# A change to a kernel

A Trainium2 kernel in Tile for eight cores. Each change is traced through the code before it is run; then its result is given, and at the end why.

## The inputs

From the reference program:

~~~python
kernel_name = 'mk_seq_preln_d1_jaxref_r4_83dd5b'
~~~

The reference program's inputs, by name, type and shape, before any split over the cores:

~~~text
L0_attn_hidden_states: bfloat16 [2, 1024, 512]
L0_attn_Wq: bfloat16 [512, 2048]
L0_attn_Wk: bfloat16 [512, 512]
L0_attn_Wv: bfloat16 [512, 512]
L0_attn_Wo: bfloat16 [2048, 512]
L0_attn_bo: bfloat16 [512]
L0_ffn_weight: bfloat16 [512, 512]
L0_ffn_scale: bfloat16 [512]
L0_ffn_expert_masks: bfloat16 [32, 512, 512]
L0_ffn_router_w: bfloat16 [32, 512]
~~~

## The kernel

This version passes the check below. Lines that stand in the diff are not repeated here, as marked.

~~~python
import math
import numpy as np
import ml_dtypes
from concourse import bass, mybir
from concourse.masks import make_identity
BF = mybir.dt.bfloat16
F32 = mybir.dt.float32
F16 = mybir.dt.float16
U32 = mybir.dt.uint32
A = mybir.AluOpType
AF = mybir.ActivationFunctionType
AX = mybir.AxisListType
# ... lines 13 to 19 stand in the diff
        "L0_attn_Wk": (None, ("core_b", "hbm")),
        "L0_attn_Wv": (None, ("core_b", "hbm")),
        "L0_ffn_weight": (("core_b", "hbm"), None),
        "L0_ffn_scale": (("core_b", "hbm"),),
        "L0_ffn_expert_masks": (None, ("core_b", "hbm"), None),
    }
def _split3(a):
    bf = ml_dtypes.bfloat16
    a = a.astype(np.float64)
    p = []
    for _ in range(3):
        v = a.astype(np.float32).astype(bf)
        p.append(v)
        a = a - v.astype(np.float64)
    return p
def _consts():
    bf = ml_dtypes.bfloat16
    inv = 1.0 / 10000.0 ** (np.arange(0, DH, 2, dtype=np.float32) / DH)
    fr = np.arange(T, dtype=np.float32)[:, None] * inv[None, :].astype(np.float32)
# ... lines 39 to 80 stand in the diff
    out = outs[0]
    cs_np, lk_np, rq_np, mats_np = _consts()
    cs_d = nc.inline_tensor(cs_np, name="rope_cs")
    lk_d = nc.inline_tensor(lk_np, name="alibi_l")
    rq_d = nc.inline_tensor(rq_np, name="alibi_r")
    mats_d = nc.inline_tensor(mats_np, name="mats")
    pid = nc.partition_id()
# ... lines 88 to 93 stand in the diff
        work = es.enter_context(tc.sbuf_pool(name="work", bufs=2))
        ps = es.enter_context(tc.psum_pool(name="ps", bufs=2))
        xt4 = [work.tile([128, 4, 512], BF, name=f"xt{i}", tag=t, bufs=1) for i, t in ((0, "P"), (1, "PT"))]
        xt = [xt4[i // 4][:, i % 4, :] for i in range(8)]
        wk = const.tile([128, 4, 128], BF, name="wk")
        wq = work.tile([128, 4, 512], BF, name="wq", tag="wq", bufs=1)
# ... lines 100 to 112 stand in the diff
            for i in range(lo, hi):
                nc.sync.dma_start(out=xt[i], in_=x[bass.ds(bidx, 1), 128 * i:128 * (i + 1), :].rearrange("b t d -> (b t) d"))
        load_x(0, 4)
        nc.scalar.dma_start(out=wk[:], in_=ins["L0_attn_Wk"].rearrange("(k p) n -> p k n", p=128))
        nc.scalar.dma_start(out=mats[:], in_=mats_d[:, :])
# ... lines 118 to 126 stand in the diff
        with nc.allow_non_contiguous_dma("tiny"):
            nc.sync.dma_start(out=scl[:], in_=ins["L0_ffn_scale"].rearrange("(p a) -> p a", a=1))
        mt = ins["L0_ffn_expert_masks"].rearrange("e o i -> (e o) i")
        for k in range(4):
            for c in range(2):
                nc.sync.dma_start_transpose(out=W[k][:].rearrange("p e o -> p (e o)")[:, 2048 * c:2048 * (c + 1)].unsqueeze(1),
# ... lines 133 to 142 stand in the diff
        idf = const.tile([128, 128], F32, name="idf")
        nc.gpsimd.tensor_copy(out=idf[:], in_=idn[:])
        idh = const.tile([128, 128], F16, name="idh")
        nc.gpsimd.tensor_copy(out=idh[:], in_=idn[:])
        iof = const.tile([128, E * CAP], F16, name="iof")
        nc.gpsimd.iota(iof[:], pattern=[[1, E * CAP]], base=0, channel_multiplier=0, allow_small_or_imprecise_dtypes=True)
# ... lines 149 to 155 stand in the diff
        nc.gpsimd.memset(m30[:], -30.0)
        rot, tri, ones = mats[:, 0:128], mats[:, 128:256], mats[:, 256:384]
        def ln_stats(src, tag):
            st = work.tile([128, 6], F32, name="st", tag="st" + tag)
            nc.vector.bn_stats(out=st[:], in_=src)
            mv = work.tile([128, 2], F32, name="mv", tag="mv" + tag)
            nc.vector.bn_aggr(out=mv[:], in_=st[:])
            ve = work.tile([128, 2], F32, name="ve", tag="ve" + tag)
            nc.vector.tensor_scalar(out=ve[:, 0:1], in0=mv[:, 1:2], scalar1=EPS, scalar2=None, op0=A.add)
            nc.gpsimd.tensor_tensor(out=ve[:, 1:2], in0=ve[:, 0:1], in1=nhalf[:], op=A.pow)
            return mv, ve
        xT = [work.tile([128, 4, 512], BF, name=f"xT{c}", tag=f"hc{c}", bufs=1) for c in range(2)]
        def ln_tile(i):
            mv, ve = ln_stats(xt[i], "a")
            nb = work.tile([128, 1], F32, name="nb", tag="nb")
# ... lines 171 to 177 stand in the diff
        qT = [[const.tile([128, 512], BF, name=f"qT{h}_{c}") for c in range(2)] for h in range(4)]
# ... lines 179 to 249 stand in the diff
            sc32 = work.tile([128, 1], F32, name="sc32", tag="sc32", bufs=1)
            nc.gpsimd.tensor_copy(out=sc32[:], in_=scl[:])
            neg = work.tile([128, 512], BF, name="neg", tag="qb")
# ... lines 253 to 264 stand in the diff
            rm = work.tile([32, 2], F32, name="rm", tag="rm", bufs=1)
            rc = work.tile([32, 512], F32, name="rcen", tag="xb", bufs=1)
# ... lines 267 to 368 stand in the diff
                            e = 16 * g + 4 * q + j
                            nc.tensor.matmul(py[32 * j:32 * j + 32, q, :], hc[k][:, 32 * e:32 * e + 32], W[k][:, e, :],
                                             start=(k == 0), stop=(k == 3), tile_position=(0, 32 * j))
                if g % 2:
# ... lines 373 to 420 stand in the diff
        qproj(0, 0)
        vproj(0)
        qproj(1, 0)
        unit(0, 0)
        qproj(2, 0)
        unit(0, 1)
        ln_tile(4)
        ln_tile(5)
        qproj(3, 0)
        unit(0, 2)
        ln_tile(6)
        ln_tile(7)
        unit(0, 3)
# ... lines 434 to 455 stand in the diff
~~~

## The check

Each version is built for the chip and then run in the instruction-level simulator with its race detector on. The run must end, and the outputs must be finite and agree with the reference within bounds. A version can fail by a data race, a semaphore race, a deadlock, NaN or inf, wrong values, a read of memory that it has not written, or a refusal by the build. The simulator fills memory that was never written with NaN and refuses most reads of bytes that still belong to an earlier tile. Tile gives a tile its slot at its first write; tiles of one tag take their slots in the order in which the code first writes them, while other ready work may be reordered; a deadlock over slots is found when the kernel is built.

## Change 1, to the kernel above

~~~diff
--- before.py
+++ after.py
@@ -13,7 +13,8 @@
 G8 = [list(range(8))]
 T, D, H, DH, E, CAP = 1024, 512, 16, 128, 32, 32
 EPS = 1e-5
-BIG = 1500.0
+BIG = 2000.0
+MW = 24
 def input_shard_spec():
     return {
         "L0_attn_Wq": (None, ("core_b", "hbm")),
@@ -39,42 +40,37 @@
     fr = np.repeat(fr, 2, axis=-1).T
     cs = np.stack([np.cos(fr), np.sin(fr)], 1).astype(np.float16)
     pos = np.arange(T)
-    lk = np.zeros((9, T), np.float32)
-    for s in range(3):
-        lk[2 * s] = (pos // 256) * 256
-        lk[2 * s + 1] = pos % 256
-        lk[6 + s] = 1.0
-    rq = np.zeros((4, 9, 4, T), np.float32)
+    lk = np.zeros((6, 128), np.float32)
+    lk[0:3] = np.arange(128)
+    lk[3:6] = 1.0
+    rq = np.zeros((4, 6, 4, T), np.float32)
     for g in range(4):
         for h in range(4):
             sl = np.float32(2.0) ** np.float32(-(4 * g + h + 1) * 8.0 / H)
             sp = _split3(np.array([sl]))
             ap = _split3(-(float(sl) * pos))
             for s in range(3):
-                rq[g, 2 * s, h] = np.float32(sp[s][0])
-                rq[g, 2 * s + 1, h] = np.float32(sp[s][0])
-                rq[g, 6 + s, h] = ap[s].astype(np.float32)
+                rq[g, s, h] = np.float32(sp[s][0])
+                rq[g, 3 + s, h] = ap[s].astype(np.float32)
     rot = np.zeros((128, 128), np.float32)
     for k in range(64):
         rot[2 * k + 1, 2 * k] = -1.0
         rot[2 * k, 2 * k + 1] = 1.0
     tri = np.triu(np.ones((128, 128), np.float32), 1)
     mats = np.concatenate([rot, tri, np.ones((128, 128), np.float32)], 1)
-    return cs, lk.astype(bf), rq.reshape(4, 9, 4 * T).astype(bf), mats.astype(bf)
+    return cs, lk.astype(bf), rq.reshape(4, 6, 4 * T).astype(bf), mats.astype(bf)
+PIECES = [(0, 512), (512, 256), (768, 256)]
 def _segments(p):
-    tiles, cur, base = [], [], 0
-    q0 = 512 * p
-    js = list(range(4 * p + 4))
-    for a in range(0, len(js), 2):
-        segs, off = [], 0
-        for j in js[a:a + 2]:
-            qlo = max(q0, 128 * j)
-            n = q0 + 512 - qlo
-            segs.append((j, qlo, n, off))
-            off += n
-        tiles.append((base, off, segs))
-        base += off
-    return tiles, base
+    q0, n = PIECES[p]
+    if p == 0:
+        return [(0, 0, 256, 2, [(2, 256, 256, 0), (3, 384, 128, 256)]),
+                (0, 0, 384, 1, [(1, 128, 384, 0)]),
+                (0, 0, 512, 1, [(0, 0, 512, 0)])]
+    d = q0 // 128
+    tiles = [(0, 0, 256, 2, [(d, q0, 256, 0), (d + 1, q0 + 128, 128, 256)])]
+    for j in range(d - 1, 0, -2):
+        tiles.append((q0 - 128 * j, 128, 256, 2, [(j, q0, 256, 0), (j - 1, q0, 256, 256)]))
+    return tiles
 def kernel(tc, ins, outs):
     nc = tc.nc
     x = ins["L0_attn_hidden_states"]
@@ -88,6 +84,7 @@
     bidx = pid // 4
     gidx = pid % 4
     dom = (pid // 4) * 4
+    dom2 = (pid // 4) * 2
     from contextlib import ExitStack
     with ExitStack() as es:
         const = es.enter_context(tc.sbuf_pool(name="const", bufs=1))
@@ -100,13 +97,16 @@
         wv = const.tile([128, 4, 128], BF, name="wv")
         mats = const.tile([128, 384], BF, name="mats")
         cs = const.tile([128, 2, T], F16, name="cs")
-        lk = const.tile([64, T], BF, name="lk")
-        rq = const.tile([64, 4, T], BF, name="rq")
+        lk = const.tile([128, 128], BF, name="lk")
+        rq = const.tile([128, 4, T], BF, name="rq")
         wgt = const.tile([128, 512], BF, name="wgt")
         scl = const.tile([128, 1], BF, name="scl")
         rw = const.tile([32, 512], BF, name="rw")
         bo = const.tile([128, 512], BF, name="bo")
-        xo = [const.tile([128, 512], BF, name=f"xo{p}") for p in range(2)]
+        FT = [n // 8 for _, n in PIECES]
+        MT = [n // 4 for _, n in PIECES]
+        JT = [n // 128 for _, n in PIECES]
+        xo = [const.tile([MT[p], 512], BF, name=f"xo{p}") for p in range(3)]
         wo = const.tile([128, 16, 512], BF, name="wo")
         W = [const.tile([128, E, 128], BF, name=f"w{k}") for k in range(4)]
         def load_x(lo, hi):
@@ -118,9 +118,9 @@
         nc.scalar.dma_start(out=wq[:], in_=ins["L0_attn_Wq"].rearrange("(k p) n -> p k n", p=128))
         nc.scalar.dma_start(out=cs[:], in_=cs_d[:, :, :])
         nc.scalar.dma_start(out=wv[:], in_=ins["L0_attn_Wv"].rearrange("(k p) n -> p k n", p=128))
-        for r in range(2):
-            nc.sync.dma_start(out=lk[32 * r:32 * r + 9, :], in_=lk_d[:, :])
-            nc.sync.dma_start(out=rq[32 * r:32 * r + 9, :, :].rearrange("k h t -> k (h t)"),
+        for r in range(4):
+            nc.sync.dma_start(out=lk[32 * r:32 * r + 6, :], in_=lk_d[:, :])
+            nc.sync.dma_start(out=rq[32 * r:32 * r + 6, :, :].rearrange("k h t -> k (h t)"),
                               in_=rq_d[bass.ds(gidx, 1), :, :].rearrange("g k n -> (g k) n"))
         load_x(4, 8)
         nc.sync.dma_start(out=wgt[:], in_=ins["L0_ffn_weight"][:, :])
@@ -133,10 +133,10 @@
                                             in_=mt[2048 * c:2048 * (c + 1), 128 * k:128 * (k + 1)])
         nc.sync.dma_start(out=rw[:], in_=ins["L0_ffn_router_w"][:, :])
         nc.sync.dma_start(out=bo[:], in_=ins["L0_attn_bo"][:].unsqueeze(0).to_broadcast([128, 512]))
-        for p in range(2):
+        for p, (q0, n) in enumerate(PIECES):
+            f = FT[p]
             for b in range(2):
-                nc.sync.dma_start(out=xo[p][64 * b:64 * b + 64, :],
-                                  in_=x[b, bass.ds(pid * 64 + 512 * p, 64), :])
+                nc.sync.dma_start(out=xo[p][f * b:f * b + f, :], in_=x[b, bass.ds(pid * f + q0, f), :])
         nc.sync.dma_start(out=wo[:], in_=ins["L0_attn_Wo"].rearrange("(k p) n -> p k n", p=128))
         idn = const.tile([128, 128], BF, name="idn")
         make_identity(nc, idn[:])
@@ -149,7 +149,7 @@
         iop = const.tile([128, 8], F32, name="iop")
         nc.gpsimd.iota(iop[:], pattern=[[128, 8]], base=0, channel_multiplier=1, allow_small_or_imprecise_dtypes=True)
         ioe = const.tile([128, E], F32, name="ioe")
-        nc.gpsimd.iota(ioe[:], pattern=[[1, E]], base=0, channel_multiplier=0, allow_small_or_imprecise_dtypes=True)
+        nc.gpsimd.iota(ioe[:], pattern=[[CAP, E]], base=0, channel_multiplier=0, allow_small_or_imprecise_dtypes=True)
         nhalf = const.tile([128, 1], F32, name="nhalf")
         nc.gpsimd.memset(nhalf[:], -0.5)
         m30 = const.tile([128, 1], F32, name="m30")
@@ -171,7 +171,7 @@
             nc.vector.scalar_tensor_tensor(out=nb[:], in0=mv[:, 0:1], scalar=-1.0, in1=ve[:, 1:2], op0=A.mult, op1=A.mult)
             xn = work.tile([128, 512], BF, name="xn", tag="xn")
             nc.scalar.activation(out=xn[:], in_=xt[i], func=AF.Identity, scale=ve[:, 1:2], bias=nb[:])
-            pt = ps.tile([128, 4, 128], BF, name="pt", tag="m")
+            pt = ps.tile([128, 4, 128], BF, name="pt", tag="m", bufs=1)
             for k in range(4):
                 nc.tensor.transpose(pt[:, k, :], xn[:, 128 * k:128 * (k + 1)], idn[:])
             nc.vector.tensor_copy(out=xT[i // 4][:, :, 128 * (i % 4):128 * (i % 4 + 1)], in_=pt[:])
@@ -179,71 +179,76 @@
         kT = [const.tile([128, 512], BF, name=f"kT{c}") for c in range(2)]
         v1 = [const.tile([128, 130], BF, name=f"v1_{i}") for i in range(8)]
         def proj_rope(dst, w, c):
-            s = ps.tile([128, 1024], F32, name="s", tag="s")
-            for k in range(4):
-                nc.tensor.matmul(s[:, 0:512], w[:, k, :], xT[c][:, k, :], start=(k == 0), stop=(k == 3))
+            s = ps.tile([128, 512], F32, name="s", tag="s", bufs=3)
+            for k in range(4):
+                nc.tensor.matmul(s[:], w[:, k, :], xT[c][:, k, :], start=(k == 0), stop=(k == 3))
             qb = work.tile([128, 512], BF, name="qb", tag="qb")
-            nc.scalar.copy(out=qb[:], in_=s[:, 0:512])
-            nc.tensor.matmul(s[:, 512:1024], rot, qb[:], start=True, stop=True)
+            nc.scalar.copy(out=qb[:], in_=s[:])
+            sr = ps.tile([128, 512], F32, name="sr", tag="s", bufs=3)
+            nc.tensor.matmul(sr[:], rot, qb[:], start=True, stop=True)
             nc.gpsimd.tensor_tensor(out=dst[:], in0=qb[:], in1=cs[:, 0, 512 * c:512 * (c + 1)], op=A.mult)
             t2 = work.tile([128, 512], BF, name="t2", tag="t2")
-            nc.vector.tensor_tensor(out=t2[:], in0=s[:, 512:1024], in1=cs[:, 1, 512 * c:512 * (c + 1)], op=A.mult)
+            nc.vector.tensor_tensor(out=t2[:], in0=sr[:], in1=cs[:, 1, 512 * c:512 * (c + 1)], op=A.mult)
             nc.vector.tensor_tensor(out=dst[:], in0=dst[:], in1=t2[:], op=A.add)
         def vproj(c):
             for i in range(4):
-                pv = ps.tile([128, 512], F32, name="pv", tag="m")
+                pv = ps.tile([128, 512], F32, name="pv", tag="t", bufs=1)
                 for k in range(4):
                     nc.tensor.matmul(pv[:, 0:128], xT[c][:, k, 128 * i:128 * (i + 1)], wv[:, k, :], start=(k == 0), stop=(k == 3))
                 nc.vector.tensor_copy(out=v1[4 * c + i][:, 0:128], in_=pv[:, 0:128])
                 nc.gpsimd.memset(v1[4 * c + i][:, 128:129], 1.0)
+        def window(a, stride, count):
+            return bass.AP(a.tensor, a.offset, [a.ap[0], (stride, count), a.ap[1]])
         def attn_unit(p, h, mine):
-            tiles, ncol = _segments(p)
-            pT = work.tile([128, 3328], BF, name="pT", tag="pT")
+            q0, n = PIECES[p]
+            tiles = _segments(p)
+            pT = work.tile([128, 1920], BF, name="pT", tag="pT")
+            th = work.tile([128, 1920], F32, name="th", tag="th")
             col = {}
-            for ti, (base, n, segs) in enumerate(tiles):
-                s = ps.tile([128, 1024], F32, name="s", tag="s")
-                two = segs[1][3] == 512
-                def alibi(si):
-                    j, qlo, w_, off = segs[si]
-                    r = 32 * si if two else 0
-                    nc.tensor.matmul(s[:, off:off + w_], lk[r:r + 9, 128 * j:128 * (j + 1)], rq[r:r + 9, h, qlo:qlo + w_],
-                                     start=True, stop=False)
-                def qk(si):
-                    j, qlo, w_, off = segs[si]
-                    nc.tensor.matmul(s[:, off:off + w_], kT[j // 4][:, 128 * (j % 4):128 * (j % 4 + 1)],
-                                     qT[h][p][:, qlo - 512 * p:qlo - 512 * p + w_], start=False, stop=True)
-                if two:
-                    alibi(0); alibi(1); qk(0); qk(1)
-                else:
-                    alibi(0); qk(0); alibi(1); qk(1)
-                for j, qlo, w_, off in segs:
-                    col[j] = (base + off, qlo)
-                if ti % 2 == 0:
-                    th = work.tile([128, 2048], F32, name="th", tag="th")
-                    b0 = base
-                nc.scalar.activation(out=th[:, base - b0:base - b0 + n], in_=s[:, 0:n], func=AF.Tanh, scale=1.0 / (30.0 * math.sqrt(DH)))
-                if ti % 2 == 1:
-                    nc.scalar.activation(out=pT[:, b0:base + n], in_=th[:, 0:base + n - b0], func=AF.Exp, scale=30.0, bias=m30[:])
-                    for j, qlo, w_, off in tiles[ti - 1][2] + segs:
-                        if qlo == 128 * j:
-                            cb = col[j][0]
-                            nc.gpsimd.affine_select(out=pT[:, cb:cb + 128], in_=pT[:, cb:cb + 128], pattern=[[1, 128]],
-                                                    compare_op=A.is_ge, fill=0.0, base=0, channel_multiplier=-1)
-            cx = ps.tile([128, 4, 256], F32, name="cx", tag="c", bufs=1)
-            for qt in range(4):
-                nj = 4 * p + qt + 1
-                for j in range(nj):
-                    cb, qlo = col[j]
-                    o = cb + 512 * p + 128 * qt - qlo
-                    nc.tensor.matmul(cx[:, qt, 0:129], pT[:, o:o + 128], v1[j][:, 0:129], start=(j == 0), stop=(j == nj - 1))
-            rc = work.tile([128, 4, 1], F32, name="rc", tag="rc")
-            nc.vector.reciprocal(out=rc[:], in_=cx[:, :, 128:129])
-            cb_ = work.tile([128, 4, 128], BF, name="cbf", tag="cbf")
-            nc.vector.tensor_tensor(out=cb_[:], in0=cx[:, :, 0:128], in1=rc[:].to_broadcast([128, 4, 128]), op=A.mult)
-            pt = ps.tile([128, 4, 128], BF, name="pt2", tag="m")
-            for qt in range(4):
-                nc.tensor.transpose(pt[:, qt, :], cb_[:, qt, :], idn[:])
-            nc.vector.tensor_copy(out=mine[:], in_=pt[:].rearrange("p a b -> p (a b)").rearrange("p (s t) -> p s t", t=64))
+            base = 0
+            for t0 in range(0, len(tiles), 2):
+                group = [(tiles[i], 32 * (i % 4), ps.tile([128, 512], F32, name="s", tag="s", bufs=3))
+                         for i in range(t0, min(t0 + 2, len(tiles)))]
+                for (rel, stride, win, cnt, segs), r, s in group:
+                    a = rq[r:r + 6, h, rel:rel + win]
+                    nc.tensor.matmul(s[:, 0:win * cnt], lk[r:r + 6, :], window(a, stride, cnt) if cnt > 1 else a, start=True, stop=False,
+                                     tile_position=(r, 0))
+                for (rel, stride, win, cnt, segs), r, s in group:
+                    for j, qlo, w_, off in segs:
+                        c = qlo // 512
+                        nc.tensor.matmul(s[:, off:off + w_], kT[j // 4][:, 128 * (j % 4):128 * (j % 4 + 1)],
+                                         qT[h][c][:, qlo - 512 * c:qlo - 512 * c + w_], start=False, stop=True)
+                for (rel, stride, win, cnt, segs), r, s in group:
+                    w_ = segs[-1][2] + segs[-1][3]
+                    nc.scalar.activation(out=th[:, base:base + w_], in_=s[:, 0:w_], func=AF.Tanh, scale=1.0 / (30.0 * math.sqrt(DH)))
+                    for j, qlo, w1, off in segs:
+                        col[j] = (base + off, qlo)
+                    base += w_
+            cut = 0
+            nc.scalar.activation(out=pT[:, cut:base], in_=th[:, cut:base], func=AF.Exp, scale=30.0, bias=m30[:])
+            for j in range(q0 // 128, (q0 + n) // 128):
+                cb = col[j][0]
+                nc.gpsimd.affine_select(out=pT[:, cb:cb + 128], in_=pT[:, cb:cb + 128], pattern=[[1, 128]],
+                                        compare_op=A.is_ge, fill=0.0, base=0, channel_multiplier=-1)
+            for half in range(n // 256):
+                cx = ps.tile([128, 2, 256], F32, name="cx", tag="c", bufs=2)
+                for qt in range(2):
+                    qs = q0 + 256 * half + 128 * qt
+                    js = sorted((j for j in col if 128 * j <= qs), reverse=False)
+                    for j in js:
+                        cb, qlo = col[j]
+                        o = cb + qs - qlo
+                        nc.tensor.matmul(cx[:, qt, 0:129], pT[:, o:o + 128], v1[j][:, 0:129], start=(j == js[0]), stop=(j == js[-1]))
+                rc = work.tile([128, 2, 1], F32, name="rc", tag="rc")
+                nc.vector.reciprocal(out=rc[:], in_=cx[:, :, 128:129])
+                cb_ = work.tile([128, 2, 128], BF, name="cbf", tag="cbf")
+                nc.vector.tensor_tensor(out=cb_[:], in0=cx[:, :, 0:128], in1=rc[:].to_broadcast([128, 2, 128]), op=A.mult)
+                pt = ps.tile([128, 2, 128], BF, name="pt2", tag="m", bufs=1)
+                for qt in range(2):
+                    nc.tensor.transpose(pt[:, qt, :], cb_[:, qt, :], idn[:])
+                ns = 256 // FT[p]
+                nc.vector.tensor_copy(out=mine[:, ns * half:ns * (half + 1), :],
+                                      in_=pt[:].rearrange("p a b -> p (a b)").rearrange("p (s t) -> p s t", t=FT[p]))
         wqT = const.tile([128, 4, 128], BF, name="wqT")
         def ffn_weights():
             pos = work.tile([128, 512], BF, name="pos", tag="xn")
@@ -253,12 +258,12 @@
             nc.vector.tensor_scalar(out=pos[:], in0=wgt[:], scalar1=0.25, scalar2=sc32[:], op0=A.is_gt, op1=A.mult)
             nc.vector.tensor_scalar(out=neg[:], in0=wgt[:], scalar1=-0.25, scalar2=sc32[:], op0=A.is_lt, op1=A.mult)
             nc.vector.tensor_tensor(out=wgt[:], in0=pos[:], in1=neg[:], op=A.subtract)
-            pt = ps.tile([128, 4, 128], BF, name="pt3", tag="m")
+            pt = ps.tile([128, 4, 128], BF, name="pt3", tag="m", bufs=1)
             for k in range(4):
                 nc.tensor.transpose(pt[:, k, :], wgt[:, 128 * k:128 * (k + 1)], idn[:])
             nc.vector.tensor_copy(out=wqT[:], in_=pt[:])
-        def ffn_mask(k, c):
-            nc.vector.tensor_tensor(out=W[k][:, 8 * c:8 * c + 8, :], in0=W[k][:, 8 * c:8 * c + 8, :],
+        def ffn_mask(k, c, eng=nc.vector):
+            eng.tensor_tensor(out=W[k][:, 8 * c:8 * c + 8, :], in0=W[k][:, 8 * c:8 * c + 8, :],
                                     in1=wqT[:, k, :].unsqueeze(1).to_broadcast([128, 8, 128]), op=A.mult)
         rwT = const.tile([128, 4, 32], F32, name="rwT")
         def router_weights():
@@ -267,102 +272,118 @@
             nc.vector.tensor_reduce(out=rm[:, 0:1], in_=rw[:], axis=AX.X, op=A.add)
             nc.vector.tensor_scalar(out=rm[:, 1:2], in0=rm[:, 0:1], scalar1=1.0 / D, scalar2=None, op0=A.mult)
             nc.vector.tensor_scalar(out=rc[:], in0=rw[:], scalar1=rm[:, 1:2], scalar2=None, op0=A.subtract)
-            pt = ps.tile([128, 4, 32], F32, name="pt4", tag="m")
+            pt = ps.tile([128, 4, 32], F32, name="pt4", tag="m", bufs=1)
             for k in range(4):
                 nc.tensor.transpose(pt[:, k, :], rc[:, 128 * k:128 * (k + 1)], idf[0:32, 0:32])
             nc.vector.tensor_copy(out=rwT[:], in_=pt[:])
-        def post(p, everyh):
-            px = ps.tile([128, 512], F32, name="px", tag="m")
-            for h in range(4):
-                for r in range(4):
-                    for b in range(2):
-                        nc.tensor.matmul(px[64 * b:64 * b + 64, :], everyh[h][:, 4 * b + r, :], wo[:, 4 * r + h, :],
-                                         start=(r == 0 and h == 0), stop=(r == 3 and h == 3), tile_position=(0, 64 * b))
-            xb = work.tile([128, 512], F32, name="xb", tag="xb", bufs=1)
-            nc.gpsimd.tensor_tensor(out=xb[:], in0=xo[p][:], in1=bo[:], op=A.add)
-            x1 = xb
-            nc.vector.tensor_tensor(out=x1[:], in0=px[:], in1=xb[:], op=A.add)
-            ht = work.tile([128, 4, 128], F32, name="ht", tag="ht", bufs=1)
-            pt = ps.tile([128, 4, 128], F32, name="pt5", tag="m")
-            for k in range(4):
-                nc.tensor.transpose(pt[:, k, :], x1[:, 128 * k:128 * (k + 1)], idf[:])
+        px = {}
+        def wo_acc(p, h):
+            f = FT[p]
+            if h == 0:
+                px[p] = ps.tile([128, 512], F32, name="px", tag="px", bufs=1)
+            for r in range(4):
+                for b in range(2):
+                    nc.tensor.matmul(px[p][f * b:f * b + f, :], everyh[p][h][:, 4 * b + r, :], wo[:, 4 * r + h, :],
+                                     start=(r == 0 and h == 0), stop=(r == 3 and h == 3), tile_position=(0, f * b))
+        def post(p):
+            m = MT[p]
+            x1 = work.tile([m, 512], F32, name="xb", tag="xb", bufs=1)
+            nc.gpsimd.tensor_tensor(out=x1[:], in0=xo[p][:], in1=bo[0:m, :], op=A.add)
+            nc.vector.tensor_tensor(out=x1[:], in0=px[p][0:m, :], in1=x1[:], op=A.add)
+            ht = work.tile([128, 4, m], F32, name="ht", tag="ht", bufs=1)
+            pt = ps.tile([128, 4, m], F32, name="pt5", tag="t", bufs=1)
+            for k in range(4):
+                nc.tensor.transpose(pt[:, k, :], x1[:, 128 * k:128 * (k + 1)], idf[0:m, 0:m])
             nc.scalar.copy(out=ht[:], in_=pt[:])
-            pl = ps.tile([128, 512], F32, name="pl", tag="m")
+            pl = ps.tile([m, 512], F32, name="pl", tag="t", bufs=1)
             for k in range(4):
                 nc.tensor.matmul(pl[:, 0:32], ht[:, k, :], rwT[:, k, :], start=(k == 0), stop=(k == 3))
-            mv, ve = ln_stats(x1[:], "b")
-            hp = work.tile([128, 512], BF, name="hp", tag="hp")
+            st = work.tile([m, 6], F32, name="stb", tag="stb")
+            nc.vector.bn_stats(out=st[:], in_=x1[:])
+            mv = work.tile([m, 2], F32, name="mvb", tag="mvb")
+            nc.vector.bn_aggr(out=mv[:], in_=st[:])
+            ve = work.tile([m, 2], F32, name="veb", tag="veb")
+            nc.vector.tensor_scalar(out=ve[:, 0:1], in0=mv[:, 1:2], scalar1=EPS, scalar2=None, op0=A.add)
+            nc.gpsimd.tensor_tensor(out=ve[:, 1:2], in0=ve[:, 0:1], in1=nhalf[0:m, :], op=A.pow)
+            hp = work.tile([m, 512], BF, name="hp", tag="hp")
             nc.vector.tensor_scalar(out=hp[:], in0=x1[:], scalar1=mv[:, 0:1], scalar2=ve[:, 1:2], op0=A.subtract, op1=A.mult)
             exchange(ev2[p], hp, repeat="R p f -> S p R f")
-            meta = work.tile([128, 8], F32, name="meta", tag="meta")
+            meta = work.tile([m, MW], F32, name="meta", tag="meta")
             nc.vector.memset(meta[:], 0.0)
-            mx = work.tile([128, 8], F32, name="mx", tag="mx")
-            ix = work.tile([128, 8], U32, name="ix", tag="ix")
+            mx = work.tile([m, 8], F32, name="mx", tag="mx")
+            ix = work.tile([m, 8], U32, name="ix", tag="ix")
             nc.vector.max_with_indices(out_max=mx[:], out_indices=ix[:], in_=pl[:, 0:32])
-            nm = work.tile([128, 1], F32, name="nm", tag="nm")
+            nm = work.tile([m, 1], F32, name="nm", tag="nm")
             nc.vector.scalar_tensor_tensor(out=nm[:], in0=mx[:, 0:1], scalar=-1.0, in1=ve[:, 1:2], op0=A.mult, op1=A.mult)
-            ex = work.tile([128, 32], F32, name="ex", tag="ex")
-            sm = work.tile([128, 1], F32, name="sm", tag="sm")
+            ex = work.tile([m, 32], F32, name="ex", tag="ex")
+            sm = work.tile([m, 1], F32, name="sm", tag="sm")
             nc.scalar.activation(out=ex[:], in_=pl[:, 0:32], func=AF.Exp, scale=ve[:, 1:2], bias=nm[:], accum_out=sm[:])
-            nc.vector.tensor_copy(out=meta[:, 1:2], in_=ix[:, 0:1])
+            nc.vector.tensor_scalar(out=meta[:, 1:2], in0=ix[:, 0:1], scalar1=float(CAP), scalar2=None, op0=A.mult)
+            nc.vector.tensor_scalar(out=meta[:, 8:24].bitcast(BF), in0=ioe[0:m, :], scalar1=meta[:, 1:2], scalar2=None, op0=A.is_equal)
             nc.vector.reciprocal(out=meta[:, 2:3], in_=ve[:, 1:2])
             nc.vector.tensor_copy(out=meta[:, 3:4], in_=mv[:, 0:1])
             nc.vector.reciprocal(out=meta[:, 0:1], in_=sm[:])
             exchange(evm[p], meta, repeat="R p f -> S p R f")
-        def moe(p, ev):
-            hbt = work.tile([128, 4, 512], BF, name="hbt", tag="wq", bufs=1)
-            nc.vector.tensor_copy(out=hbt[:], in_=ev[:, bass.ds(dom, 4), :])
-            pr = work.tile([128, 4, 8], F32, name="pr", tag="pr", bufs=1)
-            nc.vector.tensor_copy(out=pr[:], in_=evm[p][:, bass.ds(dom, 4), :])
-            meta = [pr[:, j, :] for j in range(4)]
-            hb = [hbt[:, j, :] for j in range(4)]
-            oh = work.tile([128, 4, 32], BF, name="oh", tag="oh")
-            for j in range(4):
-                nc.vector.tensor_scalar(out=oh[:, j, :], in0=ioe[:], scalar1=meta[j][:, 1:2], scalar2=None, op0=A.is_equal)
-            pk = ps.tile([128, 512], F32, name="pk", tag="m")
-            for j in range(4):
+        def own_slots(p, dst, ev, eng):
+            m, jt = MT[p], JT[p]
+            if m == 128:
+                eng(out=dst[:], in_=ev[:, bass.ds(dom, 4), :])
+            else:
+                v = ev[:].rearrange("p (a b) f -> p a b f", b=2)
+                for b in range(2):
+                    eng(out=dst[64 * b:64 * b + 64, :, :], in_=v[:, bass.ds(dom2, 2), b, :])
+        def moe(p):
+            jt = JT[p]
+            pr = work.tile([128, jt, MW], F32, name="pr", tag="pr", bufs=1)
+            own_slots(p, pr, evm[p], nc.vector.tensor_copy)
+            hbt = work.tile([128, jt, 512], BF, name="hbt", tag="wq", bufs=1)
+            own_slots(p, hbt, ev2[p], nc.vector.tensor_copy)
+            meta = [pr[:, j, :] for j in range(jt)]
+            hb = [hbt[:, j, :] for j in range(jt)]
+            oh = pr[:, :, 8:24].bitcast(BF)
+            pk = ps.tile([128, 512], F32, name="pk", tag="t", bufs=1)
+            for j in range(jt):
                 for i in range(j):
                     nc.tensor.matmul(pk[:, 32 * j:32 * j + 32], ones, oh[:, i, :], start=(i == 0), stop=False)
                 nc.tensor.matmul(pk[:, 32 * j:32 * j + 32], tri, oh[:, j, :], start=(j == 0), stop=True)
-            rk = work.tile([128, 4], F32, name="rk", tag="rk")
-            sc = work.tile([128, 4, 32], F32, name="scr", tag="scr")
-            nc.vector.tensor_tensor(out=sc[:], in0=pk[:, 0:128].rearrange("p (j e) -> p j e", j=4), in1=oh[:], op=A.mult)
+            rk = work.tile([128, jt], F32, name="rk", tag="rk")
+            sc = work.tile([128, jt, 32], F32, name="scr", tag="scr")
+            nc.vector.tensor_tensor(out=sc[:], in0=pk[:, 0:32 * jt].rearrange("p (j e) -> p j e", j=jt), in1=oh, op=A.mult)
             nc.vector.tensor_reduce(out=rk[:], in_=sc[:], axis=AX.X, op=A.add)
-            return pr, hb, meta, rk
-        def moe_round(p, pr, hb, meta, rk, base):
-            sl = work.tile([128, 4], F32, name="sl", tag="sl")
-            ov = work.tile([128, 4], F32, name="ov", tag="ov")
-            P = work.tile([128, 4, E * CAP], BF, name="P", tag="P", bufs=1)
-            slh = work.tile([128, 4], F16, name="slh", tag="slh")
-            nc.vector.tensor_scalar(out=ov[:], in0=rk[:], scalar1=base + CAP - 0.5, scalar2=BIG, op0=A.is_gt, op1=A.mult)
-            nc.vector.tensor_tensor(out=ov[:], in0=ov[:], in1=rk[:], op=A.add)
-            nc.vector.scalar_tensor_tensor(out=sl[:], in0=pr[:, :, 1], scalar=float(CAP), in1=ov[:], op0=A.mult, op1=A.add)
+            sl = work.tile([128, jt], F32, name="sl", tag="sl")
+            ov = work.tile([128, jt], F32, name="ov", tag="ov")
+            P = work.tile([128, jt, E * CAP], BF, name="P", tag="P", bufs=1)
+            slh = work.tile([128, jt], F16, name="slh", tag="slh")
+            nc.vector.tensor_scalar(out=ov[:], in0=rk[:], scalar1=CAP - 0.5, scalar2=BIG, op0=A.is_gt, op1=A.mult)
+            nc.vector.tensor_tensor(out=rk[:], in0=rk[:], in1=pr[:, :, 1], op=A.add)
+            nc.vector.tensor_tensor(out=sl[:], in0=rk[:], in1=ov[:], op=A.max)
             nc.vector.tensor_copy(out=slh[:], in_=sl[:])
-            for j in range(4):
-                nc.vector.tensor_scalar(out=P[:, j, :], in0=iof[:], scalar1=sl[:, j:j + 1], scalar2=None, op0=A.is_equal)
-            pb = ps.tile([128, 512], F32, name="pb", tag="m")
-            for j in range(4):
+            for c in range(2):
+                for j in range(jt):
+                    nc.vector.tensor_scalar(out=P[:, j, 512 * c:512 * (c + 1)], in0=iof[:, 512 * c:512 * (c + 1)], scalar1=sl[:, j:j + 1], scalar2=None,
+                                            op0=A.is_equal)
+            pb = ps.tile([128, 128 * jt], F32, name="pb", tag="m", bufs=1)
+            for j in range(jt):
                 nc.tensor.matmul(pb[:, 128 * j:128 * (j + 1)], slh[:, j:j + 1].to_broadcast([128, 128]), idh[:], start=True, stop=True)
-            sb = work.tile([128, 512], F16, name="sb", tag="sb", bufs=1)
+            sb = work.tile([128, 128 * jt], F16, name="sb", tag="sb", bufs=1)
             nc.scalar.copy(out=sb[:], in_=pb[:])
-            PT = work.tile([128, 8, 512], BF, name="PT", tag="PT", bufs=1)
-            for k in range(8):
-                nc.vector.tensor_scalar(out=PT[:, k, :], in0=sb[:], scalar1=iop[:, k:k + 1], scalar2=None, op0=A.is_equal)
+            last = p == len(PIECES) - 1
             hc2 = [work.tile([128, 2, E * CAP], BF, name="hc", tag=f"hc{c}", bufs=1) for c in range(2)]
             hc = [hc2[k // 2][:, k % 2, :] for k in range(4)]
-            for k in range(4):
-                pc = ps.tile([128, 1024], F32, name="pc", tag="s")
-                for c in range(2):
-                    for j in range(4):
-                        nc.tensor.matmul(pc[:, 512 * c:512 * (c + 1)], hb[j][:, 128 * k:128 * (k + 1)], P[:, j, 512 * c:512 * (c + 1)],
-                                         start=(j == 0), stop=(j == 3))
-                if k % 2:
-                    nc.vector.tensor_copy(out=hc[k], in_=pc[:])
-                else:
-                    nc.scalar.copy(out=hc[k], in_=pc[:])
             y = work.tile([128, 8, 128], BF, name="y", tag="ht", bufs=1)
-            for g in range(2):
-                py = ps.tile([128, 4, 128], F32, name="py", tag="m")
+            PT = work.tile([128, 8, 128 * jt], BF, name="PT", tag="PT", bufs=1)
+            def expand(c):
+                for k in range(4):
+                    pc = ps.tile([128, 512], F32, name="pc", tag="s", bufs=3) if last else ps.tile([128, 512], F32, name="pc", tag="t", bufs=1)
+                    for j in range(jt):
+                        nc.tensor.matmul(pc[:], hb[j][:, 128 * k:128 * (k + 1)], P[:, j, 512 * c:512 * (c + 1)],
+                                         start=(j == 0), stop=(j == jt - 1))
+                    if k % 2:
+                        nc.vector.tensor_copy(out=hc[k][:, 512 * c:512 * (c + 1)], in_=pc[:])
+                    else:
+                        nc.scalar.copy(out=hc[k][:, 512 * c:512 * (c + 1)], in_=pc[:])
+            def experts(g):
+                py = ps.tile([128, 4, 128], F32, name="py", tag="c", bufs=2) if last else ps.tile([128, 4, 128], F32, name="py", tag="t", bufs=1)
                 for q in range(4):
                     for k in range(4):
                         for j in range(4):
@@ -373,48 +394,57 @@
                     nc.vector.tensor_copy(out=y[:, 4 * g:4 * g + 4, :], in_=py[:])
                 else:
                     nc.scalar.copy(out=y[:, 4 * g:4 * g + 4, :], in_=py[:])
-            po = ps.tile([128, 4, 128], F32, name="po", tag="m")
-            for j in range(4):
+            expand(0)
+            for k in range(8):
+                nc.vector.tensor_scalar(out=PT[:, k, :], in0=sb[:], scalar1=iop[:, k:k + 1], scalar2=None, op0=A.is_equal)
+            rs = work.tile([128, jt, 128], F32, name="rs", tag="rs", bufs=1)
+            for j in range(jt):
+                nc.vector.tensor_scalar(out=rs[:, j, :], in0=hb[j][:, bass.ds(gidx * 128, 128)], scalar1=meta[j][:, 2:3], scalar2=meta[j][:, 3:4],
+                                        op0=A.mult, op1=A.add)
+            expand(1)
+            experts(0)
+            experts(1)
+            po = ps.tile([128, jt, 128], F32, name="po", tag="t", bufs=1)
+            fin = work.tile([128, jt, 128], BF, name="fin", tag="fin", bufs=1)
+            for j in range(jt):
                 for k in range(8):
                     nc.tensor.matmul(po[:, j, :], PT[:, k, 128 * j:128 * (j + 1)], y[:, k, :], start=(k == 0), stop=(k == 7))
-            return po
-        def finish(p, hb, meta, po):
-            fin = work.tile([128, 4, 128], BF, name="fin", tag="fin")
-            rs = work.tile([128, 4, 128], F32, name="rs", tag="xb", bufs=1)
-            for j in range(4):
-                nc.vector.tensor_scalar(out=rs[:, j, :], in0=hb[j][:, bass.ds(gidx * 128, 128)], scalar1=meta[j][:, 2:3], scalar2=meta[j][:, 3:4],
-                                        op0=A.mult, op1=A.add)
+            for j in range(jt):
                 nc.vector.scalar_tensor_tensor(out=fin[:, j, :], in0=po[:, j, :], scalar=meta[j][:, 0:1], in1=rs[:, j, :], op0=A.mult, op1=A.add)
-            return fin
+            exchange(ev3[p], fin[:].rearrange("p a b -> p (a b)"), repeat="R p (j c) -> S p j R c", sizes={"j": jt, "c": 128})
+            store(p)
         def exchange(dst, src, **kw):
             recv = sems.pop(0)
             inc = cc.remote_dma_broadcast_einops(dst[:], src[:], remote_sem=recv, **kw)
             cc.wait_inc(recv, inc, acquire=[dst[:]])
-        def store(p, ev):
+        def store(p):
+            q0, n = PIECES[p]
+            ev, f = ev3[p], FT[p]
             for b in range(2):
                 for d in range(2):
-                    r0 = 512 * p + 256 * d
-                    (nc.sync if d else nc.scalar).dma_start(out=out[b, r0:r0 + 256, :].rearrange("(j t) c -> t j c", t=64),
+                    r0 = q0 + 4 * f * d
+                    eng = nc.sync if d else nc.scalar
+                    if MT[p] == 128:
+                        eng.dma_start(out=out[b, r0:r0 + 256, :].rearrange("(j t) c -> t j c", t=64),
                                       in_=ev[64 * b:64 * b + 64, :, 4 * d:4 * d + 4, :].rearrange("t j q c -> t j (q c)"))
-        everyh = [[const.tile([128, 8, 64], BF, name=f"every{p}_{h}") for h in range(4)] for p in range(2)]
-        ev2 = [const.tile([128, 8, 512], BF, name=f"ev2_{p}") for p in range(2)]
-        evm = [const.tile([128, 8, 8], F32, name=f"evm_{p}") for p in range(2)]
-        ev3 = [const.tile([128, 4, 8, 128], BF, name=f"ev3_{p}") for p in range(2)]
-        landing = [t[:] for t in everyh[0] + everyh[1] + ev2 + evm + ev3]
-        cc = es.enter_context(tc.collective(replica_groups=G8, shared_outs=landing, sems=14))
+                    else:
+                        for a in range(2):
+                            eng.dma_start(out=out[b, r0:r0 + 128, :].rearrange("(j a t) c -> a t j c", a=2, t=32)[a],
+                                          in_=ev[64 * a + 32 * b:64 * a + 32 * b + 32, :, 4 * d:4 * d + 4, :].rearrange("t j q c -> t j (q c)"))
+        NP = range(len(PIECES))
+        everyh = [[const.tile([128, 8, FT[p]], BF, name=f"every{p}_{h}") for h in range(4)] for p in NP]
+        ev2 = [const.tile([MT[p], 8, 512], BF, name=f"ev2_{p}") for p in NP]
+        evm = [const.tile([MT[p], 8, MW], F32, name=f"evm_{p}") for p in NP]
+        ev3 = [const.tile([128, JT[p], 8, 128], BF, name=f"ev3_{p}") for p in NP]
+        landing = [t[:] for t in everyh[0] + everyh[1] + everyh[2] + ev2 + evm + ev3]
+        cc = es.enter_context(tc.collective(replica_groups=G8, shared_outs=landing, sems=len(landing)))
         sems = list(cc.sems)
         def unit(p, h):
-            mine = work.tile([128, 8, 64], BF, name="mine", tag="mine", bufs=2)
+            mine = work.tile([128, 8, FT[p]], BF, name="mine", tag="mine", bufs=2)
             attn_unit(p, h, mine)
             exchange(everyh[p][h], mine, rearrange="R p S f -> S p R f")
         def qproj(h, c):
             proj_rope(qT[h][c], wq[:, :, 128 * h:128 * (h + 1)], c)
-        def tail_b(p):
-            pr, hb, meta, rk = moe(p, ev2[p])
-            po = moe_round(p, pr, hb, meta, rk, 0.0)
-            fin = finish(p, hb, meta, po)
-            exchange(ev3[p], fin[:].rearrange("p a b -> p (a b)"), repeat="R p (j c) -> S p j R c", sizes={"j": 4, "c": 128})
-            store(p, ev3[p])
         for i in range(4):
             ln_tile(i)
         proj_rope(kT[0], wk, 0)
@@ -434,22 +464,36 @@
         proj_rope(kT[1], wk, 1)
         vproj(1)
         qproj(0, 1)
+        unit(1, 0)
         qproj(1, 1)
         router_weights()
         ffn_weights()
-        unit(1, 0)
+        unit(1, 1)
         qproj(2, 1)
+        for h in range(4):
+            wo_acc(0, h)
+        post(0)
+        unit(1, 2)
+        qproj(3, 1)
         for k in range(4):
             ffn_mask(k, 0)
             ffn_mask(k, 1)
-        qproj(3, 1)
-        unit(1, 1)
-        post(0, everyh[0])
+        unit(1, 3)
         for k in range(4):
             ffn_mask(k, 2)
             ffn_mask(k, 3)
-        unit(1, 2)
-        tail_b(0)
-        unit(1, 3)
-        post(1, everyh[1])
-        tail_b(1)
+        unit(2, 0)
+        for h in range(4):
+            wo_acc(1, h)
+        post(1)
+        unit(2, 1)
+        wo_acc(2, 0)
+        unit(2, 2)
+        wo_acc(2, 1)
+        unit(2, 3)
+        wo_acc(2, 2)
+        moe(0)
+        wo_acc(2, 3)
+        post(2)
+        moe(1)
+        moe(2)
~~~

### Trace

1. The hunks in diff order.
   - Constants: `BIG`, `MW = 24`.
   - Alibi tables: `lk` becomes 6x128 and `rq` 6 rows. `_segments` gives `(rel, stride, win, cnt, segs)` over three `PIECES`.
   - Const tiles: `lk`, `rq`, three `xo`; `FT = [64,32,32]`, `MT = [128,64,64]`, `JT = [4,2,2]`; loads at partitions 0/32/64/96.
   - `ioe` steps by 32.
   - PSUM tags: `m` 1, `s` 3, `t` 1, `c` 2, `px` 1.
   - `attn_unit`: window operand, `th` and `pT` of 1920 columns.
   - `wo_acc`, `post`, `own_slots`, `moe`, `store` rewritten; one-hot carried in `meta[:, 8:24]`.
   - Landing tiles and semaphores for three pieces; new order at the end.

2. PSUM space: 1+3+1+2+1 = 8 banks. Each tile is at most 2048 B: `cx` is 2x256x4 = 2048, `pb` 128x4x4 = 2048, `s` 2048. Eight banks fit exactly.

3. Alibi windows. Does each window match its key tile?
   - Piece 0, first tile: rel 0, stride 0, two windows of 256. Key 2 starts at query 256 and key 3 at 384, so both begin at distance 0.
   - Piece 1, j = 3: rel 512-384 = 128, and the stride of 128 gives 256 for key 2, which is 512-256.
   - Piece 2, j = 1: rel 640, windows 640..895 and 768..1023, inside T = 1024.
   - The middle AP dim steps inside the row of `rq`, as an operand needs.
   - Product: slope times local key minus slope times local query, equal to the earlier global difference.

4. Accumulation in `s`. The alibi matmul starts the bank and covers `win * cnt` columns; the `qk` matmuls add with `start=False` inside them (0..255 and 256..383 on a diagonal tile). One start per bank. Two row tiles in one group, r = 0/32 or 64/96, write separate `s` tiles. All four row offsets are loaded by `for r in range(4)`.

5. Columns of `th`: piece 0 384+384+512 = 1280; piece 1 384+512+512 = 1408; piece 2 384+3x512 = 1920. `Exp` reads `0:base`, all written by `Tanh`. In the context loop, `o = cb + qs - qlo`: piece 1, qs = 640, j = 5 gives `cb + 0`, and j = 0 gives `cb + 128`, all inside their segments. Keys 0..7 need `v1[4..7]`, written by `vproj(1)` before `unit(1, 0)`. No unwritten read here.

6. Accumulation in `cx`: qt = 0 finishes before qt = 1 starts, so the second start clears only bits of a finished group. The Trainium skill's PSUM page states that only bits are cleared, never data. `px` interleaves with other banks only; its b halves are quadrants 0-1 and 2-3, or quadrants 0 and 1, which are separate zero regions.

7. `mine`: piece 0 has ns = 4 and two halves filling 0:8; pieces 1 and 2 have ns = 8 and one half. Fully written.

8. Slots. Could `t`, with one buffer, deadlock? `pt5` is read by the copy to `ht`, then `pl` is written and read by the maximum and `Exp`. In `moe` `pk`, the four `pc`, `py` and `po` each have readers that need no later `t` tile. `px[1]` is first written after `post(0)` reads `px[0]`; `wo_acc(2, 0)` follows `post(1)`. No cycle shows.

9. One-hot and ranks. `meta[:, 8:24]` is 16 fp32 = 32 bf16, written by `is_equal` of `ioe` (32e) with `meta[:, 1:2]` (32 x index). `nc.vector.memset(meta[:], 0.0)` covers columns 4..7. `sl = max(rk + 32e, ov)` is 2000 on overflow, above 1023 and exact in fp16. For `m == 64`, rank 2a+b goes to partitions 64b.. and slot a; `dom2` is `dom/2`. The store uses the same split.

10. Semaphores: 12 `everyh` + 3 + 3 + 3 = 21 landing tiles, and 12 + 9 = 21 exchanges pop one each. Counts agree.

11. SBUF space, const pool, in bytes per partition with each slot rounded to 32.
    - `wk`, `wv` 2048; `mats` 768; `cs` 4096; `lk` 256; `rq` 8192; `wgt` 1024; `scl` 32; `rw` and `bo` 2048; `xo` 3072: 21536.
    - `wo` 16384 and `W` 32768: 70688.
    - Identities 1024, `iof` 2048, small 224: 73984.
    - `qT` 8192, `kT` 2048, `v1` 8x288 = 2304, `wqT` 1024, `rwT` 512: 88064.
    - `everyh` 8192, `ev2` 3x8192 = 24576, `evm` 3x768 = 2304, `ev3` 16384: 139520.
    - Tiles of 64 partitions still reserve their bytes on all 128.

12. Work pool.
    - `P` 8192, `PT` 8192, `wq` 4096, `hc0/1` 8192: 28672.
    - Statistics and `nb` 256; `xn`, `qb`, `t2` 6144; `pT` 7680; `th` 15360: 58112.
    - `rc` 64, `cbf` 1024, `sc32` and `rm` 64, `xb` 2048, `ht` 2048: 63360.
    - `stb`/`mvb`/`veb` 192, `hp` 2048, `meta` 192, `mx`..`sm` 512: 66304.
    - `pr` 384, `rk` 64, `scr` 1024, `sl`/`ov`/`slh` 192: 67968.
    - `sb` 1024, `rs` 2048, `fin` 1024, `mine` 2048: 74112.

13. The sum is 139520 + 74112 = 213632. The Trainium skill's SBUF page gives 224 KiB less 16 KiB scratch, about 208 KiB = 212992. The total is 640 B over. Does the same count accept the earlier kernel? Const there: +1792 (`lk`) -1024 (`xo`) -8192 (`ev2`) -1792 (`evm`) = 130304. Work: +5632 (`pT`), +1024 (`th`), +1024 (`cbf`), +512 (`oh`), +1024 (`fin`), -2048 (`rs`), -128, -256 = 80896. That is 211200, which fits, so the count agrees with the passing version. The margin depends on 32-byte rounding: without it about 900 B come off and the total would just fit.

14. Forecast: the dataflow closes at every place traced, and the riskiest new access, the strided alibi window, is closed by `rq` spanning T. The remaining fault is space: the third `ev2` landing tile and separate `rs` outweigh the smaller `pT`, `lk` and `fin`, leaving the pools 640 B past the usable row. A refusal at build would come before anything else; the thin margin leaves real doubt.

Verdict before the run: the build refuses it (chance of passing: 45 in 100).

### Result

The version was refused by the build.

~~~text
ValueError: Not enough space for pool "work" with 72.375 kb per partition, max_allocated=0 in MemoryType.SB. There was 71.59375 kb per partition left
Pool allocated at kernel.py:108
~~~

## Trying a fix

Step 13 found this. The message's 72.375 kb is step 12's 74112 B; 71.59375 kb left is 73312 B, so "work" misses by 800 B, slightly above the counted 640. Returning `rs` to the slot of `xb`, its former place, frees 2048 B.

~~~diff
--- before.py
+++ after.py
@@ -398,5 +398,5 @@
             for k in range(8):
                 nc.vector.tensor_scalar(out=PT[:, k, :], in0=sb[:], scalar1=iop[:, k:k + 1], scalar2=None, op0=A.is_equal)
-            rs = work.tile([128, jt, 128], F32, name="rs", tag="rs", bufs=1)
+            rs = work.tile([128, jt, 128], F32, name="rs", tag="xb", bufs=1)
             for j in range(jt):
                 nc.vector.tensor_scalar(out=rs[:, j, :], in0=hb[j][:, bass.ds(gidx * 128, 128)], scalar1=meta[j][:, 2:3], scalar2=meta[j][:, 3:4],
~~~

Both users of tag `xb` need at most 2048 B, so "work" falls to 72064 B and fits in 73312 B. The new wait is harmless: `rs` of `moe(0)` follows the readers of `x1` in `post(1)`, and `post(2)` waits only for `fin` of `moe(0)`, which needs nothing from `post(2)`. What remains is a second fault hidden by the refusal, in the windows, the slots or the values. Chance of passing: 80 in 100.

The patched version stopped with an error in the simulator.

~~~text
concourse.bass_interp.WorkerFailure: Worker process crashed during simulation: 1 (exit code 1), 2 (exit code 1), 3 (exit code 1), 4 (exit code 1), 5 (exit code 1), 6 (exit code 1), 7 (exit code 1), 8 (exit code 1)
Worker 1 raised RuntimeError: I-379: start=False matmul into s_374 outside an open accumulation group in that PSUM bank (none started, already stopped, or the data belongs to another group): missing start=True?
(The other workers' errors are in this exception's `raised`, and on stderr.)
~~~

### A second try, on top of the first

The first cause held: the pools now fit, and the simulator shows a second fault that the refusal hid. The message rejects a `start=False` matmul into an `s` tile with no open group in its bank. The change replaced one `alibi` start per segment by one start for all `win * cnt` columns, yet each key matmul kept `stop=True`. In the first tile of piece 0, key 2 adds to columns 0..255 and stops the group; key 3 then adds to 256..383 after the stop. Every tile with two segments repeats this, on all workers. Step 4 checked the starts and not the stops. The message cuts off no operand. The stop has to fall on the last segment alone. A start per segment, each after the previous segment's stop, would also do, but would undo the windowed operand.

~~~diff
--- before.py
+++ after.py
@@ -218,5 +218,5 @@
                         c = qlo // 512
                         nc.tensor.matmul(s[:, off:off + w_], kT[j // 4][:, 128 * (j % 4):128 * (j % 4 + 1)],
-                                         qT[h][c][:, qlo - 512 * c:qlo - 512 * c + w_], start=False, stop=True)
+                                         qT[h][c][:, qlo - 512 * c:qlo - 512 * c + w_], start=False, stop=(j == segs[-1][0]))
                 for (rel, stride, win, cnt, segs), r, s in group:
                     w_ = segs[-1][2] + segs[-1][3]
~~~

Each tile now has one start and one stop, and its keys are distinct, so `j == segs[-1][0]` holds once. `Tanh` reads after the stop. No space or count changes. The doubt is whether the single stop closes columns that the last key matmul does not write, and whether a later fault in the smaller pieces, such as `own_slots` or the store, was hidden until now. Chance of passing: 73 in 100.

The patched version passed the check.

The patched version passed, though not run on a chip. The first run shows that sharing `xb` cures the refusal; the second, which adds only the stop, shows that it clears the group error. It gives up overlap of `rs` with `x1`. "waits only for `fin` of `moe(0)`" is true of the `xb` slot alone: `post(2)` also waits for `px[2]`. "Both users of tag `xb`" is false: `rcen` of `router_weights` is a third, also of 2048 B, so the sum stands.

## Why change 1 failed

By the counts of steps 11 to 13 the change raised the const pool by 9216 B, 8192 B of it for the third `ev2` tile, and lowered "work" by only 6784 B. Before the change `rs` stood under `tag="xb"`, in a slot that another 2048 B tile already paid for.

The repaired space exposed a second rule, as the second message puts it: in the simulator a `start=False` matmul like these needs an accumulation group still open in its PSUM bank, and `stop=True` on such a matmul closes it. The earlier code gave each segment its own start and stop.

On trn2 the Trainium skill's PSUM page gives the last-matmul flag no observable effect: bits stay set until the next start over that bank and quadrant. So key 3 would add to the alibi term with either stop; the moved stop only quiets the check, and the sums on a chip would be the same without it.

On a chip. The build refuses this version, so no program exists and nothing reaches a chip.

The trace in hindsight. The forecast of a refusal was right, and steps 11 to 13 decided it. Step 12's total is the one the build reports, which settles the doubt about 32-byte rounding.

Step 13: "The total is 640 B over" is false, and so is its repeat in step 14; the shortage is 800 B. Step 11's 139520 B recounts from the printed lines, so 160 B come from something not printed or from a limit other than 212992 B; no run tells which.

Step 4 holds for the starts and the covered columns, but "One start per bank" left the stops unchecked. Step 14's "The remaining fault is space" is therefore false: the first try's run met the group error next.

Step 8: "the four `pc`" is false. `expand(0)` and `expand(1)` make eight per `moe`, and in `moe(2)` they use tag `s` and `py` uses tag `c`. Its finding of no cycle agrees with the patched version, which keeps these lines and passed.

To carry over. When a change adds landing tiles and gives a scratch tile its own tag, add up every SBUF pool in bytes with 32-byte slots, and leave a small margin for bytes that the printed lines may not show. When one start comes to cover several segments, check that the stop falls on the last of them.
